# A change to a kernel

A Trainium2 kernel in raw Bass. Each change is traced through the code before it is run; then its result is given, and at the end why.

## The inputs

From the reference program:

~~~python
kernel_name = 'mk_sandwich_d1_jaxref_r8_8ca1ba'
_drawn_inputs = setup_inputs
def setup_inputs(seed: int=0):
    np.random.seed(seed)
    _w = jnp.asarray
    def _L0_attn_setup():
        import jax, jax.numpy as jnp
        import numpy as np
        key = jax.random.key(seed)
        k1, k2, k3, k4 = jax.random.split(key, 4)
        B, S, D_in, D_state, D_out = (8, 256, 128, 128, 128)
        x = jax.random.normal(k1, (B, S, D_in), dtype=jnp.float32)
        A = jax.random.uniform(k2, (D_state,), dtype=jnp.float32) * 0.1
        B_w = jax.random.uniform(k3, (D_state, D_in), dtype=jnp.float32, minval=-0.01, maxval=0.01)
        bound = 1.0 / np.sqrt(D_state)
        kw, kb = jax.random.split(k4)
        Wo = jax.random.uniform(kw, (D_out, D_state), dtype=jnp.float32, minval=-bound, maxval=bound)
        bo = jax.random.uniform(kb, (D_out,), dtype=jnp.float32, minval=-bound, maxval=bound)
        return {'x': x, 'A': A, 'B_w': B_w, 'Wo': Wo, 'bo': bo}
    _L0_attn_in = _L0_attn_setup()
    def _L0_ffn_setup():
        import jax, jax.numpy as jnp
        import numpy as np
        B, S, H = (2, 256, 128)
        E, I, K = (8, 512, 2)
        def _moe_forward(x, gate_w, wg, wu, wd):
            b, s, h = x.shape
            x_flat = x.reshape(-1, h)
            logits = x_flat @ gate_w.T
            top_v, top_i = jax.lax.top_k(logits, K)
            probs = jax.nn.softmax(top_v.astype(jnp.float32), axis=-1).astype(logits.dtype)
            one_hot = jax.nn.one_hot(top_i, E, dtype=probs.dtype)
            combine = jnp.einsum('tk,tke->et', probs, one_hot)
            def body(acc, ws):
                wge, wue, wde, we = ws
                hidden = jax.nn.silu(x_flat @ wge.T) * (x_flat @ wue.T)
                return (acc + we[:, None] * (hidden @ wde.T), None)
            out, _ = jax.lax.scan(body, jnp.zeros_like(x_flat), (wg, wu, wd, combine))
            return out.reshape(b, s, h)
        key = jax.random.key(seed)
        ks = jax.random.split(key, 5)
        scale_h = 1.0 / np.sqrt(H)
        scale_i = 1.0 / np.sqrt(I)
        x = jax.random.normal(ks[0], (B, S, H), dtype=jnp.float32)
        gate_w = jax.random.normal(ks[1], (E, H), dtype=jnp.float32) * scale_h
        wg = jax.random.normal(ks[2], (E, I, H), dtype=jnp.float32) * scale_h
        wu = jax.random.normal(ks[3], (E, I, H), dtype=jnp.float32) * scale_h
        wd = jax.random.normal(ks[4], (E, H, I), dtype=jnp.float32) * scale_i
        return {'x': x, 'gate_w': gate_w, 'wg': wg, 'wu': wu, 'wd': wd}
    _L0_ffn_in = _L0_ffn_setup()
    _d = {'L0_attn_x': _L0_attn_in['x'], 'L0_attn_A': _L0_attn_in['A'], 'L0_attn_B_w': _L0_attn_in['B_w'], 'L0_attn_Wo': _L0_attn_in['Wo'], 'L0_attn_bo': _L0_attn_in['bo'], 'L0_ffn_gate_w': _L0_ffn_in['gate_w'], 'L0_ffn_wg': _L0_ffn_in['wg'], 'L0_ffn_wu': _L0_ffn_in['wu'], 'L0_ffn_wd': _L0_ffn_in['wd']}
    _x0 = _d['L0_attn_x']
    _d['L0_attn_x'] = jax.random.normal(jax.random.fold_in(jax.random.key(seed), 1), (32, 256, 128), dtype=_x0.dtype)
    del _x0
    return _d
def setup_inputs(seed=0):
    import zlib
    import numpy as np
    out = dict(_drawn_inputs(seed))
    spreads = {}
    factors = {}
    for name, (base, spread) in spreads.items():
        noise = np.random.default_rng([zlib.crc32(name.encode()), seed]).standard_normal(out[name].shape)
        drawn = base * np.exp(spread * noise) if base else spread * noise
        out[name] = jnp.asarray(drawn.astype(out[name].dtype))
    for name, factor in factors.items():
        out[name] = (out[name] * factor).astype(out[name].dtype)
    return out
~~~

## The kernel

This version passes the check below.

~~~python
from contextlib import ExitStack
import concourse.bass as bass
from concourse import mybir
F32 = mybir.dt.float32
F32R = mybir.dt.float32r
BF16 = mybir.dt.bfloat16
I32 = mybir.dt.int32
U32 = mybir.dt.uint32
ALU = mybir.AluOpType
ACT = mybir.ActivationFunctionType
AX = mybir.AxisListType
P = 128
EPS = 1e-5
def wait_for(eng, sem, value):
    if isinstance(value, int) and value <= 0:
        return
    eng.wait_ge(sem, value)
def wait_apart(eng, settled, sem, value):
    if not isinstance(value, int):
        eng.lower_val(value)
    eng.wait_ge(settled, 1)
    eng.wait_ge(sem, value)
def in_pairs(eng, lo, hi, step):
    if lo == 0:
        step(0, 0)
        step(1, 1)
        lo = 2
    if lo < hi:
        with eng.Fori(lo // 2, hi // 2) as i:
            step(2 * i, 0)
            step(2 * i + 1, 1)
def build(nc, x, A, B_w, Wo, bo, gate_w, wg, wu, wd, out):
    NB, S, D = x.shape
    E, I, _ = wg.shape
    TPT = P // NB
    NT = S // TPT
    GT = 4
    NG = NT // GT
    NCH = 4
    GPC = NG // NCH
    IC = I // P
    NTOK = NT * P
    CAP = NTOK + P
    MT = 2 * NTOK // P + E
    SPARE = E * CAP
    ROWS = SPARE + E * P
    assert D == P and NB * TPT == P and NG % 2 == 0 and MT % 2 == 0 and I == GT * P
    x_sorted = nc.dram_tensor("x_sorted", [ROWS, D], F32, kind="Internal").ap()
    y_listed = nc.dram_tensor("y_listed", [MT * P, D], F32, kind="Internal").ap()
    ctx = ExitStack()
    with ctx:
        def sb(name, shape, dt=F32):
            return ctx.enter_context(nc.sbuf_tensor(name, shape, dt))
        def sem(name):
            return ctx.enter_context(nc.semaphore(name))
        ps = ctx.enter_context(nc.psum_tensor("ps", [P, 8, 512], F32))
        X = sb("X", [P, NT, D])
        H = sb("H", [P, NT, P])
        wg_hi, wg_lo = sb("wg_hi", [P, E * I], F32R), sb("wg_lo", [P, E * I], F32R)
        wu_hi, wu_lo = sb("wu_hi", [P, E * I], F32R), sb("wu_lo", [P, E * I], F32R)
        wd_hi, wd_lo = sb("wd_hi", [P, E * I], F32R), sb("wd_lo", [P, E * I], F32R)
        ident = sb("ident", [P, P])
        below = sb("below", [P, P], BF16)
        ones_bf = sb("ones_bf", [P, P], BF16)
        ones_f = sb("ones_f", [P, P])
        below_f = sb("below_f", [E, E])
        half = sb("half", [P, GT])
        expert_id = sb("expert_id", [P, GT, E])
        expert_row = sb("expert_row", [P, GT, E])
        tile_no = sb("tile_no", [E, MT])
        ecol = sb("ecol", [E, 2])
        tail_row = sb("tail_row", [P, E])
        decay = sb("decay", [P, 1])
        a_col = sb("a_col", [P, 1])
        bo_row = sb("bo_row", [1, D])
        BwT, WoT = sb("BwT", [P, P]), sb("WoT", [P, P])
        gateT = sb("gateT", [P, E])
        small_w = sb("small_w", [P, 2, P])
        gate_in = sb("gate_in", [E, P])
        wstage = sb("wstage", [P, 2, 512])
        xT = sb("xT", [P, 2, 512])
        tmp = sb("tmp", [P, 2, 512])
        xh2 = sb("xh2", [P, 2, 512])
        hid = sb("hid", [P, 2, 512])
        hT_hi, hT_lo = sb("hT_hi", [P, 2, 512], F32R), sb("hT_lo", [P, 2, 512], F32R)
        xeT_hi, xeT_lo = sb("xeT_hi", [P, 2, P], F32R), sb("xeT_lo", [P, 2, P], F32R)
        y_out = sb("y_out", [P, 2, D])
        u_step = ps[:, 7, :]
        st = sb("st", [P, 2, GT, 6])
        mv = sb("mv", [P, 2, GT, 2])
        ve = sb("ve", [P, 2, GT])
        rs = sb("rs", [P, 2, GT])
        nmr = sb("nmr", [P, 2, GT])
        st2 = sb("st2", [P, 2, GT, 6])
        mv2 = sb("mv2", [P, 2, GT, 2])
        ve2 = sb("ve2", [P, 2, GT])
        rs2 = sb("rs2", [P, 2, GT])
        lg = sb("lg", [P, 2, GT, E])
        mx = sb("mx", [P, 2, GT, 8])
        mi = sb("mi", [P, 2, GT, 8], U32)
        oh = sb("oh", [P, 2, 2, GT, E])
        mem = sb("mem", [P, 2, GT, E], BF16)
        gsum = sb("gsum", [P, 2, E])
        msum = sb("msum", [P, 2, E], BF16)
        rank = sb("rank", [P, 2, GT, E])
        sel = sb("sel", [P, 2, 2, GT, E])
        pos = sb("pos", [P, 2, NT], I32)
        pos_w = sb("pos_w", [P, 2, 2, GT], I32)
        margin = sb("margin", [P, NT])
        th = sb("th", [P, NT])
        prob = sb("prob", [P, 2, NT])
        tail = sb("tail", [P, E], I32)
        cnt = sb("cnt", [E, 8])
        cnt_i = sb("cnt_i", [E, 2], I32)
        tb = sb("tb", [E, 4, MT])
        tiles = sb("tiles", [1, 2, MT], I32)
        tail_i = sb("tail_i", [P, E], I32)
        shift = sb("shift", [P, E])
        pos_f, pos_y, pos_t = sb("pos_f", [P, 2 * NT]), sb("pos_y", [P, 2 * NT]), sb("pos_t", [P, 2 * NT])
        zero = sb("zero", [P, D])
        x_in = [sem(f"x_in{c}") for c in range(NCH)]
        small_in, w_in0, w_in1 = sem("small_in"), sem("w_in0"), sem("w_in1")
        w_in = (w_in0, w_in1)
        pool_k, const_ok = sem("pool_k"), sem("const_ok")
        prep_t, prep_c = sem("prep_t"), sem("prep_c")
        w_t, w_hi_ok, w_lo_ok = sem("w_t"), sem("w_hi_ok"), sem("w_lo_ok")
        ln1_st, ln1_mv, ln1_ve, ln1_rs, ln1_x = (sem("ln1_" + n) for n in ("st", "mv", "ve", "rs", "x"))
        ln1_t, ln1_xT, bx_mm, bx_ok = sem("ln1_t"), sem("ln1_xT"), sem("bx_mm"), sem("bx_ok")
        u_ok, h_ok = sem("u_ok"), sem("h_ok")
        hs_ok, o_mm, o_st, o_mv, o_ve, o_rs, o_nm, o_n, x1_ok = (
            sem("o_" + n) for n in ("hs", "mm", "st", "mv", "ve", "rs", "nm", "n", "x1"))
        l2_st, l2_mv, l2_ve, l2_rs, l2_x, l2_t, l2_xT = (
            sem("l2_" + n) for n in ("st", "mv", "ve", "rs", "x", "t", "xT"))
        lg_mm, lg_ok, mx_ok, mi_ok, oh_ok, mem_ok, gs_ok, ms_ok = (
            sem(n) for n in ("lg_mm", "lg_ok", "mx_ok", "mi_ok", "oh_ok", "mem_ok", "gs_ok", "ms_ok"))
        rk_mm, rk_ok, sel_ok, pos_ok = (sem(n) for n in ("rk_mm", "rk_ok", "sel_ok", "pos_ok"))
        pos_kept, pos_back = sem("pos_kept"), sem("pos_back")
        scat = [sem("scat0"), sem("scat1")]
        yp, tl, ypos_ok = sem("yp"), sem("tl"), sem("ypos_ok")
        fill_ok = sem("fill_ok")
        c_mm, c_ok, t_ok = sem("c_mm"), sem("c_ok"), sem("t_ok")
        tiles_mm, tiles_ok, tail_ok, tailed = sem("tiles_mm"), sem("tiles_ok"), sem("tail_ok"), sem("tailed")
        xe_in = [sem("xe_in0"), sem("xe_in1")]
        xe_t, xe_hi, xe_lo = sem("xe_t"), sem("xe_hi"), sem("xe_lo")
        gu_mm, silu_ok, hid_ok, hT_t, hT_hi_ok, hT_lo_ok = (
            sem(n) for n in ("gu_mm", "silu_ok", "hid_ok", "hT_t", "hT_hi_ok", "hT_lo_ok"))
        y_mm, y_ok = sem("y_mm"), sem("y_ok")
        y_st = [sem("y_st0"), sem("y_st1")]
        th_ok, pr_ok = sem("th_ok"), sem("pr_ok")
        gath = [sem("gath0"), sem("gath1")]
        f_a, f_b, f_st, f_mv, f_ve, f_rs, f_n, f_ok = (
            sem("f_" + n) for n in ("a", "b", "st", "mv", "ve", "rs", "n", "ok"))
        out_ok = [sem("out_ok0"), sem("out_ok1")]
        NW = 3 * E
        def tiles4(buf, u):
            return buf[:, u, :].rearrange("p (k d) -> p k d", k=GT)
        block = ctx.enter_context(nc.Block())
        @block.sync
        def _(sp):
            for c in range(NCH):
                for s in range(TPT):
                    sp.dma_start(X[s * NB:(s + 1) * NB, c * (NT // NCH):(c + 1) * (NT // NCH), :],
                                 x[:, c * (S // NCH) + s:(c + 1) * (S // NCH):TPT, :]).then_inc(x_in[c], 16)
                if c == 0:
                    sp.dma_start(small_w[:, 0, :], B_w).then_inc(small_in, 16)
                    sp.dma_start(small_w[:, 1, :], Wo).then_inc(small_in, 16)
                    sp.dma_start(gate_in[:], gate_w).then_inc(small_in, 16)
                    sp.dma_start(bo_row[:], bo.rearrange("(a d) -> a d", a=1)).then_inc(small_in, 16)
                    sp.dma_start(a_col[:], A.rearrange("(d a) -> d a", a=1)).then_inc(small_in, 16)
            for which, w in enumerate((wg, wu, wd)):
                def load(e, u, which=which, w=w):
                    n = which * E + e
                    wait_for(sp, w_t, n - 1)
                    if which < 2:
                        src = w[bass.ds(e, 1), :, :].rearrange("a (k p) d -> p (a k) d", p=P)
                    else:
                        src = w[bass.ds(e, 1), :, :].rearrange("a d (k i) -> d (a k) i", i=P)
                    sp.dma_start(tiles4(wstage, u), src).then_inc(w_in[u], 16)
                if which == 0:
                    load(0, 0)
                    load(1, 1)
                with sp.Fori(1 if which == 0 else 0, E // 2) as i:
                    load(2 * i, 0)
                    load(2 * i + 1, 1)
            sp.wait_ge(tiles_ok, 1)
            sp.wait_ge(tailed, 16 * E)
            sp.wait_ge(fill_ok, 16 * E)
            for u in range(2):
                sp.wait_ge(scat[u], 16 * 2 * GT * NG // 2)
            def rows_of(n):
                return sp.value_load(tiles[0:1, 0, bass.ds(n, 1)], min_val=0, max_val=ROWS - P)
            def load_rows(n, u):
                wait_for(sp, xe_t, n - 1)
                sp.dma_start(wstage[:, u, 0:D], x_sorted[bass.ds(rows_of(n), P), :]).then_inc(xe_in[u], 16)
            def store_rows(n, u):
                sp.wait_ge(y_ok, n + 1)
                sp.dma_start(y_listed[bass.ds(n * P, P), :], y_out[:, u, :]).then_inc(y_st[u], 16)
            load_rows(0, 0)
            load_rows(1, 1)
            with sp.Fori(1, MT // 2) as i:
                for u in range(2):
                    load_rows(2 * i + u, u)
                    store_rows(2 * i + u - 2, u)
            store_rows(MT - 2, 0)
            store_rows(MT - 1, 1)
            def store_out(g, u):
                sp.wait_ge(f_ok, g + 1)
                for s in range(TPT):
                    dst = out.rearrange("b (g t s) d -> g s b t d", t=GT, s=TPT)
                    sp.dma_start(dst[bass.ds(g, 1), s].rearrange("a b t d -> (a b) t d"),
                                 tiles4(tmp, u)[s * NB:(s + 1) * NB]).then_inc(out_ok[u], 16)
            in_pairs(sp, 0, NG, store_out)
            for u in range(2):
                sp.wait_ge(out_ok[u], 16 * TPT * NG // 2)
        @block.gpsimd
        def _(pool):
            pool.memset(ident[:], 0.0).then_inc(pool_k, 1)
            pool.memset(below[:], 0.0).then_inc(pool_k, 1)
            pool.memset(below_f[:], 0.0).then_inc(pool_k, 1)
            pool.memset(ones_bf[:], 1.0).then_inc(const_ok, 1)
            pool.memset(ones_f[:], 1.0).then_inc(const_ok, 1)
            pool.memset(half[:], -0.5).then_inc(const_ok, 1)
            pool.memset(zero[:], 0.0).then_inc(const_ok, 1)
            pool.memset(msum[:], 0.0).then_inc(const_ok, 1)
            pool.wait_ge(pool_k, 3)
            pool.affine_select(out=ident[:], in_=ident[:], compare_op=ALU.not_equal, fill=1.0, base=0,
                               pattern=[[-1, P]], channel_multiplier=1).then_inc(const_ok, 1)
            pool.affine_select(out=below[:], in_=below[:], compare_op=ALU.is_ge, fill=1.0, base=0,
                               pattern=[[-1, P]], channel_multiplier=1).then_inc(const_ok, 1)
            pool.affine_select(out=below_f[:], in_=below_f[:], compare_op=ALU.is_ge, fill=1.0, base=0,
                               pattern=[[-1, E]], channel_multiplier=1).then_inc(const_ok, 1)
            iota = dict(allow_small_or_imprecise_dtypes=True)
            pool.iota(expert_id[:], [[0, GT], [1, E]], base=0, channel_multiplier=0, **iota).then_inc(const_ok, 1)
            pool.iota(expert_row[:], [[0, GT], [CAP, E]], base=0, channel_multiplier=0, **iota).then_inc(const_ok, 1)
            pool.iota(tile_no[:], [[1, MT]], base=0, channel_multiplier=0, **iota).then_inc(const_ok, 1)
            pool.iota(ecol[:, 0:1], [[0, 1]], base=0, channel_multiplier=1, **iota).then_inc(const_ok, 1)
            pool.iota(ecol[:, 1:2], [[0, 1]], base=0, channel_multiplier=CAP, **iota).then_inc(const_ok, 1)
            pool.iota(tail_row[:], [[CAP, E]], base=0, channel_multiplier=1, **iota).then_inc(const_ok, 1)
            pool.wait_ge(const_ok, 14)
            for k in range(E):
                pool.dma_start(x_sorted[SPARE + k * P:SPARE + (k + 1) * P, :], zero[:]).then_inc(fill_ok, 16)
            def power(ve_, rs_, ready, done):
                def step(g, u):
                    pool.wait_ge(ready, g + 1)
                    pool.tensor_tensor(rs_[:, u, :], ve_[:, u, :], half[:], ALU.pow).then_inc(done, 1)
                return step
            in_pairs(pool, 0, NG, power(ve, rs, ln1_ve, ln1_rs))
            def route(g, u):
                pool.wait_ge(o_ve, g + 1)
                pool.tensor_tensor(rs[:, u, :], ve[:, u, :], half[:], ALU.pow).then_inc(o_rs, 1)
                pool.wait_ge(o_n, GT * g + GT)
                pool.tensor_tensor(X[:, bass.ds(GT * g, GT), :], X[:, bass.ds(GT * g, GT), :],
                                   tiles4(tmp, u), ALU.add).then_inc(x1_ok, 1)
                pool.wait_ge(l2_ve, g + 1)
                pool.tensor_tensor(rs2[:, u, :], ve2[:, u, :], half[:], ALU.pow).then_inc(l2_rs, 1)
                pool.wait_ge(pos_ok, g + 1)
                pool.tensor_copy(pos[:, :, bass.ds(GT * g, GT)], pos_w[:, u, :, :]).then_inc(pos_kept, 1)
                for k in range(GT):
                    for c in range(2):
                        pool.indirect_dma_start(
                            out=x_sorted, out_offset=bass.IndirectOffsetOnAxis(
                                ap=pos_w[:, u, c, k:k + 1], axis=0),
                            in_=xh2[:, u, k * P:(k + 1) * P], in_offset=None,
                            bounds_check=ROWS - 1, oob_is_err=False).then_inc(scat[u], 16)
            in_pairs(pool, 0, NG, route)
            pool.wait_ge(tail_ok, 1)
            for e in range(E):
                pool.indirect_dma_start(
                    out=x_sorted, out_offset=bass.IndirectOffsetOnAxis(ap=tail[:, e:e + 1], axis=0),
                    in_=zero[:], in_offset=None, bounds_check=ROWS - 1, oob_is_err=False).then_inc(tailed, 16)
            for u in range(2):
                pool.wait_ge(y_st[u], 16 * MT // 2)
                pool.wait_ge(scat[u], 16 * 2 * GT * NG // 2)
            pool.wait_ge(ypos_ok, 1)
            def gather(g, u):
                wait_for(pool, f_b, GT * (g - 1))
                if not isinstance(g, int):
                    pool.wait_ge(gath[u], 8 * 2 * GT * (g - u))
                pool.tensor_copy(pos_w[:, u, :, :], pos[:, :, bass.ds(GT * g, GT)]).then_inc(pos_back, 1)
                wait_apart(pool, const_ok, pos_back, g + 1)
                for k in range(GT):
                    for c, buf in enumerate((xh2, hid)):
                        pool.indirect_dma_start(
                            out=buf[:, u, k * P:(k + 1) * P], out_offset=None, in_=y_listed,
                            in_offset=bass.IndirectOffsetOnAxis(
                                ap=pos_w[:, u, c, k:k + 1], axis=0),
                            bounds_check=MT * P - 1, oob_is_err=False).then_inc(gath[u], 16)
                pool.wait_ge(f_ve, g + 1)
                pool.tensor_tensor(rs[:, u, :], ve[:, u, :], half[:], ALU.pow).then_inc(f_rs, 1)
            in_pairs(pool, 0, NG, gather)
        @block.tensor
        def _(pe):
            pe.wait_ge(const_ok, 14)
            pe.wait_ge(small_in, 16 * 5)
            pe.transpose(ps[:, 0, 0:P], small_w[:, 0, :], ident[:])
            pe.transpose(ps[:, 0, P:2 * P], small_w[:, 1, :], ident[:])
            pe.transpose(ps[:, 0, 2 * P:2 * P + E], gate_in[:], ident[0:E, 0:E]).then_inc(prep_t, 1)
            pe.wait_ge(prep_c, 4)
            def bx_group(g, u):
                pe.wait_ge(ln1_x, GT * g + GT)
                wait_for(pe, ln1_xT, g - 1)
                for k in range(GT):
                    last = pe.transpose(ps[:, u, k * P:(k + 1) * P], xT[:, u, k * P:(k + 1) * P], ident[:])
                last.then_inc(ln1_t, 1)
                pe.wait_ge(ln1_xT, g + 1)
                wait_for(pe, bx_ok, g - 1)
                pe.matmul(ps[:, 2 + u, :], BwT[:], tmp[:, u, :], start=True, stop=True).then_inc(bx_mm, 1)
            in_pairs(pe, 0, NG, bx_group)
            def weight(n, u, i):
                pe.wait_ge(w_in[u], 16 * i + 16)
                wait_for(pe, w_lo_ok, n - 1)
                for k in range(IC):
                    last = pe.transpose(ps[:, 4 + u, k * P:(k + 1) * P], wstage[:, u, k * P:(k + 1) * P], ident[:])
                last.then_inc(w_t, 1)
            weight(0, 0, 0)
            weight(1, 1, 0)
            with pe.Fori(1, NW // 2) as i:
                weight(2 * i, 0, i)
                weight(2 * i + 1, 1, i)
            def attend(g, u):
                pe.wait_ge(hs_ok, g + 1)
                wait_for(pe, o_n, GT * (g - 1))
                pe.matmul(tiles4(ps, 4 + u), ones_f[0:1, :],
                          bo_row[:].rearrange("a (k d) -> a k d", k=1).broadcast_to([1, GT, D]),
                          start=True, stop=False)
                for k in range(GT):
                    last = pe.matmul(ps[:, 4 + u, k * P:(k + 1) * P], hid[:, u, k * P:(k + 1) * P], WoT[:],
                                     start=False, stop=k == GT - 1)
                last.then_inc(o_mm, 1)
                pe.wait_ge(l2_x, GT * g + GT)
                wait_for(pe, l2_xT, g - 1)
                for k in range(GT):
                    last = pe.transpose(ps[:, u, k * P:(k + 1) * P], xh2[:, u, k * P:(k + 1) * P], ident[:])
                last.then_inc(l2_t, 1)
                pe.wait_ge(l2_xT, g + 1)
                wait_for(pe, lg_ok, g - 1)
                for k in range(GT):
                    last = pe.matmul(ps[:, 2 + u, k * E:(k + 1) * E], xT[:, u, k * P:(k + 1) * P], gateT[:],
                                     start=True, stop=True)
                last.then_inc(lg_mm, 1)
                pe.wait_ge(mem_ok, g + 1)
                wait_for(pe, ms_ok, g)
                wait_for(pe, rk_ok, g - 1)
                rk = ps[:, 6 + u, 0:GT * E].rearrange("p (k e) -> p k e", k=GT)
                pe.matmul(rk, below[:], mem[:, u, :, :], start=True, stop=False)
                pe.matmul(rk, ones_bf[:], msum[:, (1 - u):(2 - u), :].broadcast_to([P, GT, E]),
                          start=False, stop=False)
                for k in range(GT - 1):
                    last = pe.matmul(rk[:, k + 1:GT, :], ones_bf[:],
                                     mem[:, u, k:k + 1, :].broadcast_to([P, GT - 1 - k, E]),
                                     start=False, stop=k == GT - 2)
                last.then_inc(rk_mm, 1)
            in_pairs(pe, 0, NG, attend)
            pe.wait_ge(ms_ok, NG)
            pe.wait_ge(rk_ok, NG)
            pe.matmul(ps[0:E, 0, 0:1], msum[:, 1, :], ones_bf[:, 0:1], start=True, stop=True)
            pe.matmul(ps[:, 0, E:2 * E], ones_bf[:], msum[:, 1, :], start=True, stop=True).then_inc(c_mm, 1)
            pe.wait_ge(c_ok, 1)
            pe.matmul(ps[0:E, 1, 0:1], below_f[:], cnt[:, 1:2], start=True, stop=True)
            pe.matmul(ps[0:E, 1, 1:2], ones_f[0:E, 0:E], cnt[:, 1:2], start=True, stop=True).then_inc(c_mm, 1)
            pe.wait_ge(t_ok, 1)
            pe.matmul(ps[0:1, 2, 0:MT], ones_f[0:E, 0:1], tb[:, 2, :], start=True, stop=True)
            pe.matmul(ps[0:1, 3, 0:MT], ones_f[0:E, 0:1], tb[:, 3, :], start=True, stop=True).then_inc(tiles_mm, 1)
            pe.wait_ge(tiles_ok, 1)
            pe.wait_ge(w_lo_ok, NW)
            pe.wait_ge(w_hi_ok, NW)
            def t_x(n, u, i):
                pe.wait_ge(xe_in[u], 16 * i + 16)
                wait_for(pe, xe_hi, n)
                wait_for(pe, xe_lo, n)
                pe.transpose(ps[:, 6, 0:P], wstage[:, u, 0:P], ident[:]).then_inc(xe_t, 1)
            def gate_up(n, u):
                pe.wait_ge(xe_hi, n + 1)
                pe.wait_ge(xe_lo, n + 1)
                wait_for(pe, hid_ok, n - 1)
                e = pe.value_load(tiles[0:1, 1, bass.ds(n, 1)], min_val=0, max_val=E - 1)
                for b, hi, lo in ((0, wg_hi, wg_lo), (2, wu_hi, wu_lo)):
                    acc = ps[:, b + u, :]
                    pe.matmul(acc, xeT_hi[:, u, :], hi[:, bass.ds(e * I, I)], start=True, stop=False)
                    pe.matmul(acc, xeT_hi[:, u, :], lo[:, bass.ds(e * I, I)], start=False, stop=False)
                    last = pe.matmul(acc, xeT_lo[:, u, :], hi[:, bass.ds(e * I, I)], start=False, stop=True)
                last.then_inc(gu_mm, 1)
            def t_h(n, u):
                pe.wait_ge(hid_ok, n + 1)
                wait_for(pe, hT_hi_ok, n - 1)
                wait_for(pe, hT_lo_ok, n - 1)
                for k in range(IC):
                    last = pe.transpose(ps[:, 4 + u, k * P:(k + 1) * P], hid[:, u, k * P:(k + 1) * P], ident[:])
                last.then_inc(hT_t, 1)
            def down(n, u):
                pe.wait_ge(hT_hi_ok, n + 1)
                pe.wait_ge(hT_lo_ok, n + 1)
                wait_for(pe, y_ok, n)
                e = pe.value_load(tiles[0:1, 1, bass.ds(n, 1)], min_val=0, max_val=E - 1)
                for k in range(IC):
                    h, l = hT_hi[:, u, k * P:(k + 1) * P], hT_lo[:, u, k * P:(k + 1) * P]
                    pe.matmul(ps[:, 7, 0:D], h, wd_hi[:, bass.ds(e * I + k * P, P)], start=k == 0, stop=False)
                    pe.matmul(ps[:, 7, 0:D], h, wd_lo[:, bass.ds(e * I + k * P, P)], start=False, stop=False)
                    last = pe.matmul(ps[:, 7, 0:D], l, wd_hi[:, bass.ds(e * I + k * P, P)],
                                     start=False, stop=k == IC - 1)
                last.then_inc(y_mm, 1)
            t_x(0, 0, 0)
            gate_up(0, 0)
            t_x(1, 1, 0)
            gate_up(1, 1)
            t_h(0, 0)
            with pe.Fori(1, MT // 2) as i:
                for u in range(2):
                    n = 2 * i + u
                    t_x(n, u, i)
                    gate_up(n, u)
                    t_h(n - 1, 1 - u)
                    down(n - 2, u)
            t_h(MT - 1, 1)
            down(MT - 2, 0)
            down(MT - 1, 1)
        @block.scalar
        def _(act):
            act.wait_ge(prep_c, 4)
            act.activation(decay[:], a_col[:], ACT.Exp, scale=-1.0).then_inc(prep_c, 1)
            def bx_group(g, u):
                act.wait_ge(ln1_t, g + 1)
                wait_for(act, bx_mm, g - 1)
                act.copy(tmp[:, u, :], ps[:, u, :]).then_inc(ln1_xT, 1)
                act.wait_ge(bx_mm, g + 1)
                act.copy(H[:, bass.ds(GT * g, GT), :], tiles4(ps, 2 + u)).then_inc(bx_ok, 1)
            in_pairs(act, 0, NG, bx_group)
            for which, (hi) in enumerate((wg_hi, wu_hi, wd_hi)):
                def high(e, u, which=which, hi=hi):
                    act.wait_ge(w_t, which * E + e + 1)
                    act.copy(hi[:, bass.ds(e * I, I)], ps[:, 4 + u, :]).then_inc(w_hi_ok, 1)
                with act.Fori(0, E // 2) as i:
                    high(2 * i, 0)
                    high(2 * i + 1, 1)
            with act.Fori(0, S // 2) as i:
                for u in range(2):
                    act.wait_ge(u_ok, 2 * i + u + 1)
                    act.activation(H[:].rearrange("p t c -> p (t c)")[:, bass.ds((2 * i + u) * NB, NB)],
                                   ps[:, 6 + u, 0:NB], ACT.Tanh).then_inc(h_ok, 1)
            def attend(g, u):
                act.wait_ge(h_ok, TPT * GT * g + TPT * GT)
                wait_for(act, o_mm, g - 1)
                act.copy(tiles4(hid, u), H[:, bass.ds(GT * g, GT), :]).then_inc(hs_ok, 1)
                act.wait_ge(o_nm, g + 1)
                wait_for(act, x1_ok, g - 1)
                for k in range(GT):
                    act.activation(tmp[:, u, k * P:(k + 1) * P], ps[:, 4 + u, k * P:(k + 1) * P], ACT.Identity,
                                   bias=nmr[:, u, k:k + 1], scale=rs[:, u, k:k + 1]).then_inc(o_n, 1)
                act.wait_ge(l2_t, g + 1)
                wait_for(act, lg_mm, g - 1)
                act.copy(xT[:, u, :], ps[:, u, :]).then_inc(l2_xT, 1)
            in_pairs(act, 0, NG, attend)
            act.wait_ge(lg_ok, NG)
            act.wait_ge(mx_ok, GT * NG + NG)
            act.activation(th[:], margin[:], ACT.Tanh, scale=0.5).then_inc(th_ok, 1)
            def xe_high(n, u):
                act.wait_ge(xe_t, n + 1)
                wait_for(act, gu_mm, n - 1)
                act.copy(xeT_hi[:, u, :], ps[:, 6, 0:P]).then_inc(xe_hi, 1)
            def silu(n, u):
                act.wait_ge(gu_mm, n + 1)
                wait_for(act, hid_ok, n - 1)
                act.activation(tmp[:, u, :], ps[:, u, :], ACT.Silu).then_inc(silu_ok, 1)
            def hT_high(n, u):
                act.wait_ge(hT_t, n + 1)
                wait_for(act, y_mm, n - 1)
                act.copy(hT_hi[:, u, :], ps[:, 4 + u, :]).then_inc(hT_hi_ok, 1)
            xe_high(0, 0)
            silu(0, 0)
            xe_high(1, 1)
            silu(1, 1)
            hT_high(0, 0)
            with act.Fori(1, MT // 2) as i:
                for u in range(2):
                    n = 2 * i + u
                    xe_high(n, u)
                    silu(n, u)
                    hT_high(n - 1, 1 - u)
            hT_high(MT - 1, 1)
        @block.vector
        def _(dve):
            dve.wait_ge(small_in, 16 * 5)
            dve.tensor_scalar(a_col[:], a_col[:], 10.0, None, ALU.min).then_inc(prep_c, 1)
            dve.wait_ge(prep_t, 1)
            dve.tensor_copy(BwT[:], ps[:, 0, 0:P]).then_inc(prep_c, 1)
            dve.tensor_copy(WoT[:], ps[:, 0, P:2 * P]).then_inc(prep_c, 1)
            dve.tensor_copy(gateT[:], ps[:, 0, 2 * P:2 * P + E]).then_inc(prep_c, 1)
            def stats(src, g, st_, mv_, ve_, u, s_st, s_mv, s_ve):
                for k in range(GT):
                    dve.bn_stats(st_[:, u, k, :], src(k)).then_inc(s_st, 1)
                wait_apart(dve, const_ok, s_st, GT * g + GT)
                for k in range(GT):
                    dve.bn_aggr(mv_[:, u, k, :], st_[:, u, k, :]).then_inc(s_mv, 1)
                dve.wait_ge(s_mv, GT * g + GT)
                dve.tensor_scalar(ve_[:, u, :], mv_[:, u, :, 1], EPS, None, ALU.add).then_inc(s_ve, 1)
            def ln1(g, u):
                wait_for(dve, ln1_rs, g - 1)
                stats(lambda k: X[:, bass.ds(GT * g + k, 1), :], g, st, mv, ve, u, ln1_st, ln1_mv, ln1_ve)
                dve.wait_ge(ln1_rs, g + 1)
                wait_for(dve, ln1_t, g - 1)
                for k in range(GT):
                    dve.tensor_scalar(xT[:, u, k * P:(k + 1) * P], X[:, bass.ds(GT * g + k, 1), :],
                                      mv[:, u, k, 0:1], rs[:, u, k:k + 1],
                                      ALU.subtract, ALU.mult).then_inc(ln1_x, 1)
            for c in range(NCH):
                dve.wait_ge(x_in[c], 16 * TPT)
                in_pairs(dve, c * GPC, (c + 1) * GPC, ln1)
            for which, (hi, lo) in enumerate(((wg_hi, wg_lo), (wu_hi, wu_lo), (wd_hi, wd_lo))):
                def low(e, u, which=which, hi=hi, lo=lo):
                    dve.wait_ge(w_hi_ok, which * E + e + 1)
                    dve.tensor_tensor(lo[:, bass.ds(e * I, I)], ps[:, 4 + u, :],
                                      hi[:, bass.ds(e * I, I)].bitcast(F32), ALU.subtract).then_inc(w_lo_ok, 1)
                with dve.Fori(0, E // 2) as i:
                    low(2 * i, 0)
                    low(2 * i + 1, 1)
            Hf = H[:].rearrange("p t c -> p (t c)")
            dve.wait_ge(prep_c, 5)
            dve.wait_ge(bx_ok, NG)
            dve.tensor_copy(ps[:, 6, 0:NB], Hf[:, 0:NB]).then_inc(u_ok, 1)
            def linear(t, u):
                dve.wait_ge(h_ok, t)
                dve.scalar_tensor_tensor(out=ps[:, 6 + u, 0:NB], in0=Hf[:, bass.ds((t - 1) * NB, NB)],
                                         scalar=decay[:, 0:1], in1=Hf[:, bass.ds(t * NB, NB)],
                                         op0=ALU.mult, op1=ALU.add).then_inc(u_ok, 1)
            linear(1, 1)
            with dve.Fori(1, S // 2) as i:
                linear(2 * i, 0)
                linear(2 * i + 1, 1)
            def attend(g, u):
                dve.wait_ge(o_mm, g + 1)
                stats(lambda k: ps[:, 4 + u, k * P:(k + 1) * P], g, st, mv, ve, u, o_st, o_mv, o_ve)
                dve.wait_ge(o_rs, g + 1)
                dve.scalar_tensor_tensor(out=nmr[:, u, :], in0=mv[:, u, :, 0], scalar=-1.0, in1=rs[:, u, :],
                                         op0=ALU.mult, op1=ALU.mult).then_inc(o_nm, 1)
                dve.wait_ge(x1_ok, g + 1)
                stats(lambda k: X[:, bass.ds(GT * g + k, 1), :], g, st2, mv2, ve2, u, l2_st, l2_mv, l2_ve)
                dve.wait_ge(l2_rs, g + 1)
                if not isinstance(g, int):
                    dve.wait_ge(scat[u], 8 * 2 * GT * (g - u))
                for k in range(GT):
                    dve.tensor_scalar(xh2[:, u, k * P:(k + 1) * P], X[:, bass.ds(GT * g + k, 1), :],
                                      mv2[:, u, k, 0:1], rs2[:, u, k:k + 1],
                                      ALU.subtract, ALU.mult).then_inc(l2_x, 1)
                dve.wait_ge(lg_mm, g + 1)
                dve.tensor_copy(lg[:, u, :, :], ps[:, 2 + u, 0:GT * E].rearrange("p (k e) -> p k e", k=GT)
                                ).then_inc(lg_ok, 1)
                wait_apart(dve, const_ok, lg_ok, g + 1)
                for k in range(GT):
                    dve.max(out=mx[:, u, k, :], in_=lg[:, u, k, :]).then_inc(mx_ok, 1)
                wait_apart(dve, const_ok, mx_ok, (GT + 1) * g + GT)
                for k in range(GT):
                    dve.max_index(mi[:, u, k, :], mx[:, u, k, :], lg[:, u, k, :]).then_inc(mi_ok, 1)
                dve.tensor_tensor(margin[:, bass.ds(GT * g, GT)], mx[:, u, :, 0], mx[:, u, :, 1],
                                  ALU.subtract).then_inc(mx_ok, 1)
                dve.wait_ge(mi_ok, GT * g + GT)
                for c in range(2):
                    dve.tensor_tensor(oh[:, u, c, :, :], expert_id[:],
                                      mi[:, u, :, c:c + 1].broadcast_to([P, GT, E]),
                                      ALU.is_equal).then_inc(oh_ok, 1)
                dve.wait_ge(oh_ok, 2 * g + 2)
                dve.tensor_tensor(mem[:, u, :, :], oh[:, u, 0, :, :], oh[:, u, 1, :, :], ALU.add).then_inc(mem_ok, 1)
                dve.wait_ge(mem_ok, g + 1)
                dve.tensor_reduce(gsum[:, u, :], mem[:, u, :, :].rearrange("p k e -> p e k"), AX.X,
                                  ALU.add).then_inc(gs_ok, 1)
                dve.wait_ge(gs_ok, g + 1)
                wait_for(dve, ms_ok, g)
                wait_for(dve, rk_mm, g)
                dve.tensor_tensor(msum[:, u, :], gsum[:, u, :], msum[:, 1 - u, :], ALU.add).then_inc(ms_ok, 1)
                dve.wait_ge(rk_mm, g + 1)
                dve.tensor_tensor(rank[:, u, :, :], ps[:, 6 + u, 0:GT * E].rearrange("p (k e) -> p k e", k=GT),
                                  expert_row[:], ALU.add).then_inc(rk_ok, 1)
                dve.wait_ge(rk_ok, g + 1)
                for c in range(2):
                    dve.tensor_tensor(sel[:, u, c, :, :], oh[:, u, c, :, :], rank[:, u, :, :],
                                      ALU.mult).then_inc(sel_ok, 1)
                dve.wait_ge(sel_ok, 2 * g + 2)
                wait_for(dve, pos_kept, g - 1)
                with nc.allow_low_precision(reason="whole numbers below 2^24"):
                    dve.tensor_reduce(pos_w[:, u, :, :], sel[:, u, :, :, :], AX.X, ALU.add).then_inc(pos_ok, 1)
            dve.wait_ge(const_ok, 14)
            in_pairs(dve, 0, NG, attend)
            dve.wait_ge(c_mm, 1)
            cs = sem("cs")
            dve.tensor_scalar(cnt_i[:, 0:1], ps[0:E, 0, 0:1], float(P - 1), None, ALU.add).then_inc(cs, 1)
            dve.tensor_tensor(tail[:], ps[:, 0, E:2 * E], tail_row[:], ALU.add).then_inc(tail_ok, 1)
            dve.tensor_scalar(tail_i[:], ps[:, 0, E:2 * E], float(P - 1), None, ALU.add).then_inc(tl, 1)
            dve.wait_ge(tl, 1)
            dve.tensor_single_scalar(tail_i[:], tail_i[:], 7, ALU.arith_shift_right).then_inc(tl, 1)
            dve.wait_ge(tl, 2)
            dve.tensor_scalar(shift[:], tail_i[:], float(P), -float(CAP), ALU.mult, ALU.add).then_inc(tl, 1)
            dve.wait_ge(cs, 1)
            dve.tensor_single_scalar(cnt_i[:, 1:2], cnt_i[:, 0:1], 7, ALU.arith_shift_right).then_inc(cs, 1)
            dve.wait_ge(cs, 2)
            dve.tensor_copy(cnt[:, 1:2], cnt_i[:, 1:2]).then_inc(c_ok, 1)
            dve.wait_ge(c_ok, 1)
            dve.wait_ge(c_mm, 2)
            dve.tensor_copy(cnt[:, 2:3], ps[0:E, 1, 0:1]).then_inc(cs, 1)
            dve.tensor_tensor(cnt[:, 3:4], ps[0:E, 1, 0:1], cnt[:, 1:2], ALU.add).then_inc(cs, 1)
            dve.tensor_copy(cnt[:, 6:7], ps[0:E, 1, 1:2]).then_inc(cs, 1)
            dve.wait_ge(cs, 5)
            dve.scalar_tensor_tensor(out=cnt[:, 4:5], in0=cnt[:, 2:3], scalar=-float(P), in1=ecol[:, 1:2],
                                     op0=ALU.mult, op1=ALU.add).then_inc(cs, 1)
            dve.tensor_scalar(cnt[:, 5:6], cnt[:, 6:7], -float(P), float(SPARE), ALU.mult, ALU.add
                              ).then_inc(cs, 1)
            dve.tensor_scalar(tb[:, 0, :], tile_no[:], cnt[:, 2:3], None, ALU.is_ge).then_inc(cs, 1)
            dve.wait_ge(cs, 8)
            dve.scalar_tensor_tensor(out=tb[:, 1, :], in0=tile_no[:], scalar=cnt[:, 3:4], in1=tb[:, 0, :],
                                     op0=ALU.is_lt, op1=ALU.mult).then_inc(cs, 1)
            dve.tensor_scalar(tb[:, 2, :], tile_no[:], float(P), cnt[:, 4:5], ALU.mult, ALU.add).then_inc(cs, 1)
            dve.wait_ge(cs, 10)
            dve.tensor_tensor(tb[:, 2, :], tb[:, 2, :], tb[:, 1, :], ALU.mult).then_inc(cs, 1)
            dve.tensor_scalar(tb[:, 3, :], tb[:, 1, :], ecol[:, 0:1], None, ALU.mult).then_inc(cs, 1)
            dve.tensor_scalar(tb[0:1, 0, :], tile_no[0:1, :], cnt[0:1, 6:7], None, ALU.is_ge).then_inc(cs, 1)
            dve.wait_ge(cs, 13)
            dve.tensor_scalar(tb[0:1, 1, :], tile_no[0:1, :], float(P), cnt[0:1, 5:6], ALU.mult,
                              ALU.add).then_inc(cs, 1)
            dve.wait_ge(cs, 14)
            dve.tensor_tensor(tb[0:1, 1, :], tb[0:1, 1, :], tb[0:1, 0, :], ALU.mult).then_inc(cs, 1)
            dve.wait_ge(cs, 15)
            dve.tensor_tensor(tb[0:1, 2, :], tb[0:1, 2, :], tb[0:1, 1, :], ALU.add).then_inc(t_ok, 1)
            dve.wait_ge(tiles_mm, 1)
            dve.tensor_copy(tiles[:, 0, :], ps[0:1, 2, 0:MT]).then_inc(cs, 1)
            dve.wait_ge(cs, 16)
            dve.tensor_copy(tiles[:, 1, :], ps[0:1, 3, 0:MT]).then_inc(tiles_ok, 1)
            dve.wait_ge(th_ok, 1)
            dve.tensor_scalar(prob[:, 0, :], th[:], 0.5, 0.5, ALU.mult, ALU.add).then_inc(pr_ok, 1)
            dve.tensor_scalar(prob[:, 1, :], th[:], -0.5, 0.5, ALU.mult, ALU.add).then_inc(pr_ok, 1)
            dve.wait_ge(pos_kept, NG)
            dve.tensor_copy(pos_f[:], pos[:].rearrange("p c t -> p (c t)")).then_inc(yp, 1)
            dve.wait_ge(yp, 1)
            dve.wait_ge(tl, 3)
            dve.tensor_copy(pos_y[:], pos_f[:]).then_inc(yp, 1)
            for e in range(1, E):
                dve.wait_ge(yp, 2 * e)
                dve.tensor_scalar(pos_t[:], pos_f[:], float(e * CAP), shift[:, e - 1:e], ALU.is_ge,
                                  ALU.mult).then_inc(yp, 1)
                dve.wait_ge(yp, 2 * e + 1)
                dve.tensor_tensor(pos_y[:], pos_y[:], pos_t[:], ALU.add).then_inc(yp, 1)
            dve.wait_ge(yp, 2 * E)
            dve.tensor_copy(pos[:].rearrange("p c t -> p (c t)"), pos_y[:]).then_inc(ypos_ok, 1)
            def xe_low(n, u):
                dve.wait_ge(xe_hi, n + 1)
                wait_for(dve, gu_mm, n - 1)
                dve.tensor_tensor(xeT_lo[:, u, :], ps[:, 6, 0:P], xeT_hi[:, u, :].bitcast(F32),
                                  ALU.subtract).then_inc(xe_lo, 1)
            def hidden(n, u):
                dve.wait_ge(silu_ok, n + 1)
                wait_for(dve, hT_t, n - 1)
                dve.tensor_tensor(hid[:, u, :], tmp[:, u, :], ps[:, 2 + u, :], ALU.mult).then_inc(hid_ok, 1)
            def hT_low(n, u):
                dve.wait_ge(hT_hi_ok, n + 1)
                wait_for(dve, y_mm, n - 1)
                dve.tensor_tensor(hT_lo[:, u, :], ps[:, 4 + u, :], hT_hi[:, u, :].bitcast(F32),
                                  ALU.subtract).then_inc(hT_lo_ok, 1)
            def y_copy(n, u, i):
                dve.wait_ge(y_mm, n + 1)
                wait_for(dve, y_st[u], 16 * i)
                dve.tensor_copy(y_out[:, u, :], ps[:, 7, 0:D]).then_inc(y_ok, 1)
            xe_low(0, 0)
            hidden(0, 0)
            xe_low(1, 1)
            hidden(1, 1)
            hT_low(0, 0)
            with dve.Fori(1, MT // 2) as i:
                for u in range(2):
                    n = 2 * i + u
                    xe_low(n, u)
                    hidden(n, u)
                    hT_low(n - 1, 1 - u)
                    y_copy(n - 2, u, i - 1)
            hT_low(MT - 1, 1)
            y_copy(MT - 2, 0, MT // 2 - 1)
            y_copy(MT - 1, 1, MT // 2 - 1)
            dve.wait_ge(pr_ok, 2)
            def finish(g, u):
                if isinstance(g, int):
                    dve.wait_ge(gath[u], 16 * 2 * GT)
                else:
                    dve.wait_ge(gath[u], 8 * 2 * GT * (g - u) + 16 * 2 * GT)
                    dve.wait_ge(out_ok[u], 8 * TPT * (g - u))
                for k in range(GT):
                    c = slice(k * P, (k + 1) * P)
                    dve.tensor_scalar(tmp[:, u, c], xh2[:, u, c], prob[:, 0, bass.ds(GT * g + k, 1)], None,
                                      ALU.mult).then_inc(f_a, 1)
                dve.wait_ge(f_a, GT * g + GT)
                for k in range(GT):
                    c = slice(k * P, (k + 1) * P)
                    dve.scalar_tensor_tensor(out=tmp[:, u, c], in0=hid[:, u, c],
                                             scalar=prob[:, 1, bass.ds(GT * g + k, 1)], in1=tmp[:, u, c],
                                             op0=ALU.mult, op1=ALU.add).then_inc(f_b, 1)
                dve.wait_ge(f_b, GT * g + GT)
                stats(lambda k: tmp[:, u, k * P:(k + 1) * P], g, st, mv, ve, u, f_st, f_mv, f_ve)
                dve.wait_ge(f_rs, g + 1)
                for k in range(GT):
                    c = slice(k * P, (k + 1) * P)
                    dve.tensor_scalar(tmp[:, u, c], tmp[:, u, c], mv[:, u, k, 0:1], rs[:, u, k:k + 1],
                                      ALU.subtract, ALU.mult).then_inc(f_n, 1)
                dve.wait_ge(f_n, GT * g + GT)
                dve.tensor_tensor(tiles4(tmp, u), tiles4(tmp, u), X[:, bass.ds(GT * g, GT), :],
                                  ALU.add).then_inc(f_ok, 1)
            in_pairs(dve, 0, NG, finish)
_INS = ['L0_attn_x', 'L0_attn_A', 'L0_attn_B_w', 'L0_attn_Wo', 'L0_attn_bo', 'L0_ffn_gate_w',
        'L0_ffn_wg', 'L0_ffn_wu', 'L0_ffn_wd']
def kernel(**inputs):
    import numpy as _np
    import concourse.bacc as _bacc
    from concourse import mybir as _mybir
    from concourse.bass_utils import run_bass_kernel_spmd as _run
    nc = _bacc.Bacc("TRN2", target_bir_lowering=False, num_devices=1)
    arrays, args = {}, []
    for name in _INS:
        a = _np.ascontiguousarray(inputs[name])
        arrays[f"in_{name}_dram"] = a
        args.append(nc.dram_tensor(f"in_{name}_dram", a.shape, _mybir.dt.from_np(a.dtype),
                                   kind="ExternalInput").ap())
    shape = inputs['L0_attn_x'].shape
    args.append(nc.dram_tensor("out_0_dram", shape, _mybir.dt.float32, kind="ExternalOutput").ap())
    build(nc, *args)
    r = _run(nc, [arrays], core_ids=[0])
    return r.results[0]["out_0_dram"]
~~~

## The check

Each version is built for the chip and then run in the instruction-level simulator with its race detector on. The run must end, and the outputs must be finite and agree with the reference within bounds. A version can fail by a data race, a semaphore race, a deadlock, NaN or inf, wrong values, a read of memory that it has not written, or a refusal by the build. The simulator fills memory that was never written with NaN and refuses most reads of bytes that still belong to an earlier tile. The race detector takes semaphore waits and drains, with what follows from them, as order. Queue order serves between TensorE's matmuls and transposes, except in the row-tile case below; on another engine it does not order a compute instruction's write after an earlier compute instruction's read, whatever the distance. It also counts as data races, when nothing orders them, two engines on one PSUM bank and 32-partition quadrant, reads included; two matmuls from different row tiles of one tiling mode into one bank and quadrant; and two Pool instructions in which different Q7 cores both read or both write the same 16 partitions, the cores being counted from each operand's start partition. A wait on an engine's compute instruction covers its earlier compute instructions. Most reads of SBUF or PSUM bytes last written under another tensor's name are refused, padding included.

## Change 1, to the kernel above

~~~diff
--- before.py
+++ after.py
@@ -42,9 +42,10 @@
     NTOK = NT * P
     CAP = NTOK + P
     MT = 2 * NTOK // P + E
+    XB = 4
     SPARE = E * CAP
     ROWS = SPARE + E * P
-    assert D == P and NB * TPT == P and NG % 2 == 0 and MT % 2 == 0 and I == GT * P
+    assert D == P and NB * TPT == P and NG % 2 == 0 and MT % XB == 0 and XB % 2 == 0 and I == GT * P
     x_sorted = nc.dram_tensor("x_sorted", [ROWS, D], F32, kind="Internal").ap()
     y_listed = nc.dram_tensor("y_listed", [MT * P, D], F32, kind="Internal").ap()
     ctx = ExitStack()
@@ -85,6 +86,7 @@
         hT_hi, hT_lo = sb("hT_hi", [P, 2, 512], F32R), sb("hT_lo", [P, 2, 512], F32R)
         xeT_hi, xeT_lo = sb("xeT_hi", [P, 2, P], F32R), sb("xeT_lo", [P, 2, P], F32R)
         y_out = sb("y_out", [P, 2, D])
+        xe = wstage[:, 0, :].rearrange("p (b d) -> p b d", b=XB)
         u_step = ps[:, 7, :]
         st = sb("st", [P, 2, GT, 6])
         mv = sb("mv", [P, 2, GT, 2])
@@ -140,7 +142,7 @@
         fill_ok = sem("fill_ok")
         c_mm, c_ok, t_ok = sem("c_mm"), sem("c_ok"), sem("t_ok")
         tiles_mm, tiles_ok, tail_ok, tailed = sem("tiles_mm"), sem("tiles_ok"), sem("tail_ok"), sem("tailed")
-        xe_in = [sem("xe_in0"), sem("xe_in1")]
+        xe_in = [sem(f"xe_in{b}") for b in range(XB)]
         xe_t, xe_hi, xe_lo = sem("xe_t"), sem("xe_hi"), sem("xe_lo")
         gu_mm, silu_ok, hid_ok, hT_t, hT_hi_ok, hT_lo_ok = (
             sem(n) for n in ("gu_mm", "silu_ok", "hid_ok", "hT_t", "hT_hi_ok", "hT_lo_ok"))
@@ -182,6 +184,7 @@
                 with sp.Fori(1 if which == 0 else 0, E // 2) as i:
                     load(2 * i, 0)
                     load(2 * i + 1, 1)
+            sp.wait_ge(w_t, NW)
             sp.wait_ge(tiles_ok, 1)
             sp.wait_ge(tailed, 16 * E)
             sp.wait_ge(fill_ok, 16 * E)
@@ -189,18 +192,20 @@
                 sp.wait_ge(scat[u], 16 * 2 * GT * NG // 2)
             def rows_of(n):
                 return sp.value_load(tiles[0:1, 0, bass.ds(n, 1)], min_val=0, max_val=ROWS - P)
-            def load_rows(n, u):
-                wait_for(sp, xe_t, n - 1)
-                sp.dma_start(wstage[:, u, 0:D], x_sorted[bass.ds(rows_of(n), P), :]).then_inc(xe_in[u], 16)
+            def load_rows(n, b):
+                wait_for(sp, xe_t, n - XB + 1)
+                sp.dma_start(xe[:, b, :], x_sorted[bass.ds(rows_of(n), P), :]).then_inc(xe_in[b], 16)
             def store_rows(n, u):
                 sp.wait_ge(y_ok, n + 1)
                 sp.dma_start(y_listed[bass.ds(n * P, P), :], y_out[:, u, :]).then_inc(y_st[u], 16)
-            load_rows(0, 0)
-            load_rows(1, 1)
-            with sp.Fori(1, MT // 2) as i:
-                for u in range(2):
-                    load_rows(2 * i + u, u)
-                    store_rows(2 * i + u - 2, u)
+            for b in range(XB):
+                load_rows(b, b)
+            store_rows(0, 0)
+            store_rows(1, 1)
+            with sp.Fori(1, MT // XB) as i:
+                for b in range(XB):
+                    load_rows(XB * i + b, b)
+                    store_rows(XB * i + b - 2, b % 2)
             store_rows(MT - 2, 0)
             store_rows(MT - 1, 1)
             def store_out(g, u):
@@ -364,16 +369,16 @@
             pe.wait_ge(tiles_ok, 1)
             pe.wait_ge(w_lo_ok, NW)
             pe.wait_ge(w_hi_ok, NW)
-            def t_x(n, u, i):
-                pe.wait_ge(xe_in[u], 16 * i + 16)
+            def t_x(n, b, i):
+                pe.wait_ge(xe_in[b], 16 * i + 16)
                 wait_for(pe, xe_hi, n)
                 wait_for(pe, xe_lo, n)
-                pe.transpose(ps[:, 6, 0:P], wstage[:, u, 0:P], ident[:]).then_inc(xe_t, 1)
+                pe.transpose(ps[:, 6, 0:P], xe[:, b, :], ident[:]).then_inc(xe_t, 1)
             def gate_up(n, u):
+                e = pe.value_load(tiles[0:1, 1, bass.ds(n, 1)], min_val=0, max_val=E - 1)
                 pe.wait_ge(xe_hi, n + 1)
                 pe.wait_ge(xe_lo, n + 1)
                 wait_for(pe, hid_ok, n - 1)
-                e = pe.value_load(tiles[0:1, 1, bass.ds(n, 1)], min_val=0, max_val=E - 1)
                 for b, hi, lo in ((0, wg_hi, wg_lo), (2, wu_hi, wu_lo)):
                     acc = ps[:, b + u, :]
                     pe.matmul(acc, xeT_hi[:, u, :], hi[:, bass.ds(e * I, I)], start=True, stop=False)
@@ -388,10 +393,10 @@
                     last = pe.transpose(ps[:, 4 + u, k * P:(k + 1) * P], hid[:, u, k * P:(k + 1) * P], ident[:])
                 last.then_inc(hT_t, 1)
             def down(n, u):
+                e = pe.value_load(tiles[0:1, 1, bass.ds(n, 1)], min_val=0, max_val=E - 1)
                 pe.wait_ge(hT_hi_ok, n + 1)
                 pe.wait_ge(hT_lo_ok, n + 1)
                 wait_for(pe, y_ok, n)
-                e = pe.value_load(tiles[0:1, 1, bass.ds(n, 1)], min_val=0, max_val=E - 1)
                 for k in range(IC):
                     h, l = hT_hi[:, u, k * P:(k + 1) * P], hT_lo[:, u, k * P:(k + 1) * P]
                     pe.matmul(ps[:, 7, 0:D], h, wd_hi[:, bass.ds(e * I + k * P, P)], start=k == 0, stop=False)
@@ -403,14 +408,22 @@
             gate_up(0, 0)
             t_x(1, 1, 0)
             gate_up(1, 1)
+            t_x(2, 2, 0)
             t_h(0, 0)
-            with pe.Fori(1, MT // 2) as i:
-                for u in range(2):
-                    n = 2 * i + u
-                    t_x(n, u, i)
-                    gate_up(n, u)
-                    t_h(n - 1, 1 - u)
-                    down(n - 2, u)
+            gate_up(2, 0)
+            t_x(3, 3, 0)
+            t_h(1, 1)
+            down(0, 0)
+            gate_up(3, 1)
+            with pe.Fori(1, MT // XB) as i:
+                for b in range(XB):
+                    n = XB * i + b
+                    t_x(n, b, i)
+                    t_h(n - 2, b % 2)
+                    down(n - 3, 1 - b % 2)
+                    gate_up(n, b % 2)
+            t_h(MT - 2, 0)
+            down(MT - 3, 1)
             t_h(MT - 1, 1)
             down(MT - 2, 0)
             down(MT - 1, 1)
@@ -469,13 +482,17 @@
             silu(0, 0)
             xe_high(1, 1)
             silu(1, 1)
-            hT_high(0, 0)
-            with act.Fori(1, MT // 2) as i:
+            for n in (2, 3):
+                xe_high(n, n % 2)
+                hT_high(n - 2, n % 2)
+                silu(n, n % 2)
+            with act.Fori(2, MT // 2) as i:
                 for u in range(2):
                     n = 2 * i + u
                     xe_high(n, u)
+                    hT_high(n - 2, u)
                     silu(n, u)
-                    hT_high(n - 1, 1 - u)
+            hT_high(MT - 2, 0)
             hT_high(MT - 1, 1)
         @block.vector
         def _(dve):
@@ -660,14 +677,22 @@
             hidden(0, 0)
             xe_low(1, 1)
             hidden(1, 1)
+            xe_low(2, 0)
             hT_low(0, 0)
-            with dve.Fori(1, MT // 2) as i:
+            hidden(2, 0)
+            xe_low(3, 1)
+            hT_low(1, 1)
+            y_copy(0, 0, 0)
+            hidden(3, 1)
+            with dve.Fori(2, MT // 2) as i:
                 for u in range(2):
                     n = 2 * i + u
                     xe_low(n, u)
+                    hT_low(n - 2, u)
+                    y_copy(n - 3, 1 - u, i - 2 if u == 0 else i - 1)
                     hidden(n, u)
-                    hT_low(n - 1, 1 - u)
-                    y_copy(n - 2, u, i - 1)
+            hT_low(MT - 2, 0)
+            y_copy(MT - 3, 1, MT // 2 - 2)
             hT_low(MT - 1, 1)
             y_copy(MT - 2, 0, MT // 2 - 1)
             y_copy(MT - 1, 1, MT // 2 - 1)
~~~

### Trace

1. The hunks in order, with NB=32, TPT=4, NT=64, NG=16, NTOK=8192, E=8 and MT=128+8=136.
 - Constants: `XB = 4`, and the assert now asks for `MT % XB`.
 - `xe`: a view of `wstage[:, 0, :]` as four blocks of 128 columns.
 - Semaphores: `xe_in` grows from two to four.
 - SP: adds `sp.wait_ge(w_t, NW)`. `load_rows` goes four deep with wait `xe_t >= n - XB + 1`. The prologue is now four loads then `store_rows(0)`, `store_rows(1)`. The loop has four steps over i=1..33.
 - PE: `t_x` reads `xe[:, b, :]`. `value_load` moves ahead of the waits in `gate_up` and `down`. There is a new prologue, and the loop order is `t_x(n)`, `t_h(n-2)`, `down(n-3)`, `gate_up(n)`. The epilogue is new.
 - ACT: `hT_high(n-2)` now sits between `xe_high` and `silu`.
 - DVE: `hT_low(n-2)` and `y_copy(n-3)` now sit before `hidden(n)`.

2. Shapes. 136 % 4 = 0, so the assert holds and MT//XB = 34. `wstage[:, 0, :]` is [128, 512], which splits as 4 x 128. `xe[:, b, :]` is [128, 128], a legal fp32 SBUF operand for a transpose and a legal DMA destination. No new tensor is allocated, so no space question arises. Two semaphores are added. The printed list stays near 110 names, against the 256 the Trainium skill's overview gives per core.

3. Do the row loads overwrite weight data still being read? Loads 0..3 all land in half 0 of `wstage`, last read by a weight transpose. `sp.wait_ge(w_t, NW)` asks for 24, the total that `weight` increments. `w_t` is attached to each group's last transpose, and PE had itself waited on `w_in` for the DMA data. Both the earlier writes and the reads are therefore ordered before load 0.

4. Are the `xe` slots reused safely? Load n overwrites the slot of tile n-4, whose transpose brings `xe_t` to n-3. The wait is n-4+1 = n-3. For n=4 it is 1, and for n=135 it is 132. Each `xe_in[b]` has one DMA in flight: load n is issued only after t_x(n-4), which waited for that semaphore's previous full count. For n=4, `16 * i + 16` is 32, which matches two loads on `xe_in[0]`. This closes.

5. Moved `value_load` on PE: it reads `tiles[0:1, 1, n]`, written by DVE under `tiles_ok`. `pe.wait_ge(tiles_ok, 1)` stands before the first `gate_up`, so reading it earlier inside the function loses nothing.

6. First trips on PE. t_x(0), gate_up(0), t_x(1), gate_up(1), t_x(2) (needs `xe_hi`, `xe_lo` >= 2), t_h(0), gate_up(2) (needs `hid_ok` 1), t_x(3), t_h(1), down(0), gate_up(3).
 ACT runs xe_high(2) (needs `gu_mm` 1), hT_high(0), silu(2), xe_high(3), hT_high(1), silu(3).
 DVE runs xe_low(2), hT_low(0), hidden(2) (needs `silu_ok` 3, `hT_t` 1), xe_low(3), hT_low(1), y_copy(0), hidden(3).
 Every producer stands ahead of its consumer, and loads 0..3 need no tile progress. The prologue completes with `y_mm` = 1 and `y_ok` = 1.

7. SP over the same stretch: loads 0..3 issue, then `store_rows(0, 0)` waits `y_ok >= 1`, met by y_copy(0). Next comes `store_rows(1, 1)`, which waits `sp.wait_ge(y_ok, n + 1)` = 2. Who brings `y_ok` to 2? It is y_copy(1), the DVE loop's first trip (i=2, u=0, n=4, `y_copy(n - 3, ...)`), which waits `y_mm >= 2`. `y_mm` reaches 2 only with down(1).

8. Where is down(1) on PE? The prologue holds only `down(0, 0)`. down(1) is `down(n - 3, 1 - b % 2)` in the loop with i=1, b=0, n=4. It follows `t_x(n, b, i)` in the same body. t_x(4) begins with `pe.wait_ge(xe_in[0], 32)`, and only load 4 supplies the second 16.

9. Where is load 4 on SP? It is `load_rows(XB * i + b, b)` with i=1, b=0, placed after `store_rows(1, 1)`. The cycle is:
 - SP holds load 4 behind `y_ok >= 2`.
 - `y_ok` 2 needs `y_mm` 2, from down(1).
 - PE holds down(1) behind `xe_in[0] >= 32`, from load 4.

 Could something else advance `xe_in[0]` or `y_ok`? `xe_in[0]` is incremented only by `load_rows`, and `y_ok` only by `y_copy`. Could PE pass the blocked wait? A semaphore wait blocks its own instruction stream. The Trainium skill's TensorE page limits reordering to pulling LDWEIGHTS ahead, with matmuls in program order.

10. DVE at the stall: its loop's first instruction, xe_low(4), waits `xe_hi >= 5`, which needs t_x(4) and xe_high(4), so DVE stalls even before reaching y_copy(1). That is a second cycle through the same load. Every later trip has the same shape: load n follows store(n-3) on SP, while down(n-3) follows t_x(n) on PE.

11. Remaining places. Bank 6: t_x(n) waits `xe_hi` and `xe_lo` at n. Bank 4+u: t_h(2) would wait both hT counts at 1. Bank 7: down(n) waits `y_ok >= n`. `hT_hi`: hT_high(2) waits `y_mm >= 1`. `hid`: hidden(2) waits `hT_t >= 1`. `y_out`: y_copy(2, 0, 1) waits `y_st[0] >= 16`, which store 0 gives. `tmp`: silu(2) waits `hid_ok >= 1`. In the instructions that run before the stall, no pair is left unordered.

12. Weighing: data and semaphore ordering hold up to tile 3. The wait cycle between `store_rows(1, 1)` on SP and `t_x(4, 0, 1)` on PE does not depend on timing, so the forecast is a hang at the start of the expert tile loop, before any output row is written.

Verdict before the run: it deadlocks (chance of passing: 2 in 100).

### Result

The version deadlocked.

~~~text
DeadlockException: Deadlock detected!
simulate(): machine quiescent with 5 timeline(s) still parked — deadlock:
  Core 0: SP waits for DVE, DVE waits for ACT, ACT waits for PE, PE waits for SP.
  The program has branches, so an instruction said to be still to come may never run.
  Core 0: SP is stuck at I-219 (DMACopy, kernel.py:200): y_ok (Sem182) is 1 and must be >= 2. DVE I-3325 (TensorCopy, kernel.py:675) would add 1, but comes 6 instructions after I-3309, where DVE is stuck; 4 more instructions would add to it.
  Core 0: DVE is stuck at I-3309 (RegisterAlu, just before kernel.py:661): xe_hi (Sem173) is 4 and must be >= 5. ACT I-2193 (TensorCopy, kernel.py:472) would add 1, but comes 1 instruction after I-2191, where ACT is stuck; 1 more instruction would add to it.
  Core 0: ACT is stuck at I-2191 (RegisterAlu, just before kernel.py:472): xe_t (Sem172) is 4 and must be >= 5. PE I-1274 (Matmult, kernel.py:376) would add 1, but comes 2 instructions after I-1271, where PE is stuck; 3 more instructions would add to it.
  Core 0: PE is stuck at I-1271 (RegisterAlu, just before kernel.py:376): xe_in0 (Sem168) is 16 and must be >= 32. SP I-247 (DMACopy, kernel.py:197) would add 16, but comes 9 instructions after I-219, where SP is stuck.
  Core 0: PL is stuck at I-673 (EventSemaphore, just before kernel.py:284): y_st0 (Sem183) is 16 and must be >= 1088. SP I-259 (DMACopy, kernel.py:200) would add 16, but comes 12 instructions after I-219, where SP is stuck; 2 more instructions would add to it.
~~~

## Trying a fix

Step 9 found this: SP's I-219 is `store_rows(1, 1)`, with `y_ok` at 1 and not 2, and PE's I-1271 is `t_x(4, 0, 1)`, with `xe_in0` at 16 and not 32. The stores must trail the loads by three tiles, as `down(n - 3, ...)` trails `t_x(n)`.

~~~diff
--- before.py
+++ after.py
@@ -202,9 +202,9 @@
                 load_rows(b, b)
             store_rows(0, 0)
-            store_rows(1, 1)
             with sp.Fori(1, MT // XB) as i:
                 for b in range(XB):
                     load_rows(XB * i + b, b)
-                    store_rows(XB * i + b - 2, b % 2)
+                    store_rows(XB * i + b - 3, 1 - b % 2)
+            store_rows(MT - 3, 1)
             store_rows(MT - 2, 0)
             store_rows(MT - 1, 1)
~~~

Load n now follows store(n-4), whose `down(n - 4)` needs only loads up to n-1, so no cycle remains. Stores cover 0, then 1 to 132, then 133 to 135: 68 per `y_st` semaphore, matching Pool's 1088. `y_copy(n - 3)` needs store(n-5), issued before load n-1. The remaining risk is an order fault in the loops that the hang hid, but the waits for each reused slot and bank hold when recounted. Chance of passing: 93 in 100.

The patched version passed the check.

The pass confirms that the cycle is gone and that the longer loops leave no fault in the simulator; no chip ran the patched version. It cures the fault with no added wait. It gives up only the issue of store n-3 before load n. The try's "must trail the loads by three tiles" is too strict: three is the least lag that leaves no cycle, and a lag of four would leave none either. The patch was tested only as a whole.

## Why change 1 failed

Each engine runs its waits in program order, so the store ahead of load n must be of a tile whose copy does not stand behind the use of load n. Before the change load n also followed store n-3, but `down(n - 3)` and `y_copy(n - 3)` stood in the step of tile n-1, ahead of `t_x(n)` and `xe_low(n)`. The waits are real semaphore waits, so a chip would hang too (not run).

The trace in hindsight. Steps 7 to 9 decided it, and step 10 gives the cycle that the message prints, through DVE, ACT and PE back to load 4. Step 2 says "near 110 names", while the printed semaphores after the change count to 100. The result bears out step 6's prologue. The pass of the patched version, which leaves the `xe` slots and the PE, ACT and DVE order as they were, supports steps 3, 4 and 11 in the simulator.

To carry over. When a software pipeline is deepened on the compute engines, recheck the queue that both loads and stores: the store placed before load n must be of a tile whose copy does not itself stand behind the use of load n, in the prologue as well as in the loop.
